# A change to a kernel

A Trainium2 kernel in Tile. Each change is traced through the code before it is run; then its result is given, and at the end why.

## The inputs

From the reference program:

~~~python
kernel_name = 'mk_gnn_preln_d1_gnn_r8_fca230'
_drawn_inputs = setup_inputs
def setup_inputs(seed: int=0):
    np.random.seed(seed)
    _w = jnp.asarray
    def _rec_inputs():
        import jax
        import jax.numpy as jnp
        _gk = jax.random.key(seed)
        x = -0.000202 + 1 * jax.random.normal(jax.random.fold_in(_gk, 1), (6250, 64), jnp.float32)
        _s = jax.random.randint(jax.random.fold_in(_gk, 2), (100000,), 0, 6250, jnp.int32)
        _d = jax.random.randint(jax.random.fold_in(_gk, 3), (100000,), 0, 6250, jnp.int32)
        _loop = jnp.arange(6250, dtype=jnp.int32)
        src = jnp.concatenate([_s, _d, _loop])
        dst = jnp.concatenate([_d, _s, _loop])
        _o = jnp.argsort(dst, stable=True)
        src = src[_o]
        dst = dst[_o]
        edge_attr_64 = -5.16925e-05 + 1.00005 * jax.random.normal(jax.random.fold_in(_gk, 11), (206250, 64), jnp.float32)
        return (x, src, dst, edge_attr_64)
    x, src, dst, edge_attr_64 = _rec_inputs()
    def _L0_gnn_setup():
        import jax, jax.numpy as jnp
        import numpy as np
        N_NODES = 12500
        N_EDGES = 200000
        D = 64
        key = jax.random.key(seed)
        ks = jax.random.split(key, 7)
        x = jax.random.normal(ks[0], (N_NODES, D), dtype=jnp.float32)
        edge_index = jax.random.randint(ks[1], (2, N_EDGES), 0, N_NODES, dtype=jnp.int64)
        edge_attr = jax.random.normal(ks[2], (N_EDGES, D), dtype=jnp.float32)
        s = 1.0 / np.sqrt(D)
        W1 = jax.random.normal(ks[3], (D, D), dtype=jnp.float32) * s
        b1 = jnp.zeros((D,), dtype=jnp.float32)
        W2 = jax.random.normal(ks[4], (D, D), dtype=jnp.float32) * s
        b2 = jnp.zeros((D,), dtype=jnp.float32)
        return {'x': x, 'edge_index': edge_index, 'edge_attr': edge_attr, 'W1': W1, 'b1': b1, 'W2': W2, 'b2': b2}
    _L0_gnn_all = _L0_gnn_setup()
    _L0_gnn_in = {k: v for k, v in _L0_gnn_all.items() if k in ('W1', 'b1', 'W2', 'b2')}
    del _L0_gnn_all
    return {'x': x, 'src': src, 'dst': dst, 'edge_attr_64': edge_attr_64, 'L0_gnn_W1': _L0_gnn_in['W1'], 'L0_gnn_b1': _L0_gnn_in['b1'], 'L0_gnn_W2': _L0_gnn_in['W2'], 'L0_gnn_b2': _L0_gnn_in['b2']}
def setup_inputs(seed=0):
    import zlib
    import numpy as np
    out = dict(_drawn_inputs(seed))
    spreads = {'L0_gnn_b1': (0.0, 0.8), 'L0_gnn_b2': (0.0, 0.8)}
    factors = {}
    for name, (base, spread) in spreads.items():
        noise = np.random.default_rng([zlib.crc32(name.encode()), seed]).standard_normal(out[name].shape)
        drawn = base * np.exp(spread * noise) if base else spread * noise
        out[name] = jnp.asarray(drawn.astype(out[name].dtype))
    for name, factor in factors.items():
        out[name] = (out[name] * factor).astype(out[name].dtype)
    return out
~~~

## The kernel

This version passes the check below. Parts that the changes do not touch are left out, as marked.

~~~python
from contextlib import ExitStack
import concourse.bass as bass
import concourse.tile as tile
from concourse import mybir
from concourse.bass import ds
from concourse.masks import make_identity
from concourse._compat import with_exitstack
F32 = mybir.dt.float32
I32 = mybir.dt.int32
I16 = mybir.dt.int16
BF16 = mybir.dt.bfloat16
F16 = mybir.dt.float16
# ... lines 13 to 16 left out
N, E, D = 6250, 206250, 64
P = 128
G = 6
GE = P * G
NG = E // GE
# ... lines 22 to 28 left out
CP = C + G
# ... lines 30 to 32 left out
NB = N // (P * R)
# ... lines 34 to 37 left out
H = 3
PP, RR = 128, 49
NP = PP * RR
assert (PP - 1) * RR < N <= NP
LASTR = N - (PP - 1) * RR
PARTS, BB = 24, 2
S = 32
J = P // S
assert PARTS * BB == RR - 1 and PP == P and PARTS % J == 0
Q = PARTS * S // P
XH = 25
CUTS = [0, 13, 25, 37, 49]
assert CUTS[-1] == RR and XH in CUTS
RAW = 3
# ... lines 52 to 66 stand in the diff
HALF_LAST = 2.0 ** -24 * (1 + 2.0 ** -9)
NUDGE, ODD = 0.12 * 2.0 ** -12, 0.35 * 2.0 ** -12
CHECKS = [NG // 4, NG // 2, 3 * NG // 4, NG - 12]
READY = [min(NG, -(-E * P * R * (c + 1) // (N * GE)) + 1) for c in range(NB)]
@with_exitstack
def kernel_body(
    ctx: ExitStack,
    tc: tile.TileContext,
# ... lines 75 to 84 left out
    out: bass.AP,
):
    nc = tc.nc
    ctx.enter_context(tc.manual_schedule())
    const = ctx.enter_context(tc.tile_pool(name="const", bufs=1))
    work = ctx.enter_context(tc.tile_pool(name="work", bufs=2))
    rank = ctx.enter_context(tc.tile_pool(name="rank", bufs=2))
    dram = ctx.enter_context(tc.tile_pool(name="dram", bufs=1, space=bass.MemoryType.DRAM))
# ... lines 93 to 99 stand in the diff
    assert (PP - 1) * RR + XH <= N
    xs = [lnp.tile([PP, n, D], F32, name=f"x{i}", bufs=1) for i, n in enumerate((XH, RR - XH))]
    def x_rows(r, n):
        i = r // XH
        return xs[i][:, r - i * XH:r - i * XH + n]
    eps_sb = const.tile([P, 1], F32, name="eps_sb")
    nc.vector.memset(eps_sb, EPS)
    def x_load(eng, p0, p1, r0, r1, n0):
        i = r0 // XH
        eng.dma_start(out=xs[i][p0:p1, r0 - i * XH:r1 - i * XH].rearrange("p r d -> p (r d)"),
                      in_=bass.AP(tensor=x.tensor, offset=x.offset + n0 * D,
                                  ap=[[RR * D, p1 - p0], [1, (r1 - r0) * D]]))
    low = 112
    x_load(nc.scalar, PP - 1, PP, XH, LASTR, (PP - 1) * RR + XH)
    x_load(nc.scalar, PP - 1, PP, LASTR, RR, 0)
# ... lines 115 to 128 left out
    w2_sb = const.tile([P, D], F32, name="w2_sb")
    b1_sb = const.tile([P, 1], F32, name="b1_sb")
    b2_sb = const.tile([P, D], F32, name="b2_sb")
    ident = lnp.tile([P, P], F32, name="ident", bufs=1)
    make_identity(nc, ident)
    slots = const.tile([P, W], F32, name="slots")
    nc.gpsimd.iota(slots, pattern=[[1, W]], base=1, channel_multiplier=0,
                   allow_small_or_imprecise_dtypes=True)
    ones = const.tile([P, P], F32, name="ones")
    nc.vector.memset(ones, 1.0)
    from0 = const.tile([P, S, H], F16, name="from0")
    nc.gpsimd.iota(from0, pattern=[[1, S], [0, H]], base=AMONG, channel_multiplier=0, allow_small_or_imprecise_dtypes=True)
    ident_b = const.tile([P, P], BF16, name="ident_b")
    nc.vector.tensor_copy(ident_b, ident)
    from_b = const.tile([P, PARTS, H], F16, name="from_b")
    nc.gpsimd.iota(from_b, pattern=[[1, PARTS], [0, H]], base=BIAS // STEP, channel_multiplier=0,
# ... lines 145 to 165 stand in the diff
    nodes_of = const.tile([P, BB + 1], F32, name="nodes_of")
    nc.gpsimd.iota(nodes_of, pattern=[[PP, BB + 1]], base=1, channel_multiplier=1, allow_small_or_imprecise_dtypes=True)
    hp = const.tile([PP, RR, 2, D], F16, name="hp")
    h_rows = dram.tile([NP, D], F32, name="h_rows")
    z = const.tile([P, N + W], F32, name="z")
    zero = const.tile([P, 1], F32, name="zero")
    nc.vector.memset(zero, 0.0)
    nc.vector.memset(z[:D, N:], 0.0)
    eas = [const.tile([P, 2, G, D], F32, name=f"ea{i}") for i in range(EAS)]
    xgs = [const.tile([P, 2, H, D], F32, name=f"xg{i}") for i in range(RING)]
    RAWS = (F0 + 1) // 2
    set_of = {g: (k, i) for k, gs in enumerate(GROUPS) for i, g in enumerate(gs)}
    set_of.update((g, (g // 2 - RAWS, g % 2)) for g in range(F0))
    def ring(ts, g):
        k, i = set_of[g]
        return ts[(k + RAWS) % len(ts)][:, i]
    raws = {}
    def rows_of(g):
        if g >= F0:
            return ring(xgs, g)
        if g not in raws:
            raws[g] = lnp.tile([P, G, D], F32, name="xr", bufs=F0)
        return raws[g]
    def attr_load(ea, g):
        if g < NG:
            nc.sync.dma_start(out=ea.rearrange("p j d -> p (j d)"),
                              in_=edge_attr[g * GE:(g + 1) * GE, :].rearrange("(p j) d -> p (j d)", j=G))
        else:
            nc.sync.dma_start(out=ea[:, G - CT:G - 1].rearrange("p j d -> p (j d)"),
                              in_=edge_attr[C * P:(C + TJ) * P, :].rearrange("(p j) d -> p (j d)", j=TJ))
# ... lines 196 to 212 stand in the diff
            gather(rows_of(g)[:, lo:], src_sb[:, g * G + lo:g * G + hi], hi - lo, x if g < RAW else h_rows, behind[lo:])
    def load(g, behind=()):
        attr_load(ring(eas, g), g)
        fetch(g, behind)
    def attr_set(k):
        gs = GROUPS[k]
        if len(gs) == 2 and gs[1] < NG:
            g = gs[0]
            nc.sync.dma_start(out=eas[(k + RAWS) % EAS].rearrange("p g j d -> p g (j d)"),
                              in_=edge_attr[g * GE:(g + 2) * GE, :].rearrange("(g p j) d -> p g (j d)", g=2, j=G))
        else:
# ... lines 224 to 232 stand in the diff
        load(g)
    tail_load(dst_sb, dst_tail)
    tail_load(src_sb, src_tail)
    part = const.tile([P, NCH, CC], F16, name="part")
    node = const.tile([P, NCH, CC], F16, name="node")
    assert PARTS <= S
    assert 3 * CC * max(to - c for c, to in zip(PLACED, PLACED[1:])) <= 2 * WB
    def in_all(t, n):
# ... lines 241 to 256 stand in the diff
        yield
        it = nc.vector.tensor_scalar(second, off, 1.0 / PARTS, (RR + 0.5) / PARTS - 0.5, op0=ALU.mult, op1=ALU.add)
        if c0 == 2:
            paces.append(it)
        yield
        nc.vector.scalar_tensor_tensor(node[:, c0:c1], second, float(PP), row, op0=ALU.mult, op1=ALU.add)
        yield
        nc.vector.tensor_scalar(third, second, float(BB), quarter[:, 0:1], op0=ALU.is_equal, op1=ALU.mult)
        yield
        nc.vector.scalar_tensor_tensor(off, second, float(-PARTS), off, op0=ALU.mult, op1=ALU.add)
        yield
# ... lines 268 to 274 stand in the diff
        ats[c] = rank.tile([P, RG, PARTS, H], F16, name="at")
        nc.vector.tensor_tensor(ats[c], over(part[:, c], PARTS), in_all(from_b, PARTS), ALU.is_equal)
    def rank_count(c):
        ps = psum.tile([P, RG, PARTS, H], F32, name="rows", bufs=1)
        at = ats[c]
        nc.tensor.matmul(ps, upper, at, start=True, stop=False)
        for d in range(1, H):
            last = nc.tensor.matmul(ps[:, :, :, d:], ones_b, at[:, :, :, :H - d], start=False, stop=(d == H - 1))
        if c < 3:
            beats.append(last)
        made[c] = ps
    def rank_of(c):
        ranks[c] = rank.tile([P, CC], F16, name="rank_of")
        with nc.allow_low_precision("a rank and AMONG make a whole number below 2048"):
# ... lines 289 to 298 stand in the diff
    def rank_marks(c):
        marks[c] = mark_rows[c % 2]
        nc.vector.tensor_tensor(marks[c][:, :, :PARTS], ats.pop(c), over(node[:, c], PARTS), ALU.mult)
    def rank_holds(c):
        holds[c] = rank.tile([P, RG, S, H], F16, name="holds", bufs=1)
        it = nc.vector.tensor_tensor(holds[c], over(ranks[c], S), in_all(from0, S), ALU.is_equal)
        if c == 0:
# ... lines 306 to 324 stand in the diff
        ps = psum.tile([n * S, 2, n * S], F32, name="rows", bufs=1)
        mk, oh = marks.pop(c), holds.pop(c)
        for u in range(2):
            for t in range(H):
                row = lambda a: a[:, u * n:(u + 1) * n, :, t].rearrange("p g s -> p (g s)")
                last = nc.tensor.matmul(ps[:, u], row(mk), row(oh), start=(t == 0), stop=(t == H - 1))
        if c < 2:
            beats.append(last)
        made[c] = ps
    def sourced(c):
        ps, n = made.pop(c), RG // 2
        col = rank.tile([PARTS, RG * S], I16, name="source")
        for i in range(n):
            nc.scalar.copy(col.rearrange("m (u i s) -> m u i s", u=2, s=S)[:, :, i],
                           ps[i * S:i * S + PARTS, :, i * S:(i + 1) * S])
        e, odd = divmod(c, 2)
        if not odd:
            lines[e] = dram.tile([SETS, PARTS, 4 * S], I16, name="source_row", bufs=3)
        u = odd * RG
        for to in (4, 6) if not odd else (8, 12):
            d, v, n = u // 4, u % 4 * S, (to - u) * S
# ... lines 346 to 352 stand in the diff
    def next_turn():
        turns_made[0] += 1
        return turns[turns_made[0] % 4]
    def ln_head(r, n):
        xv = x_rows(r, n)
        s = lnp.tile([PP, n], F32, name="ln_s")
        nc.vector.tensor_reduce(s, xv, AX.X, ALU.add)
        nc.vector.tensor_scalar_mul(s, s, 1.0 / D)
        nc.vector.tensor_tensor(xv, xv, s.unsqueeze(2).to_broadcast([PP, n, D]), ALU.subtract)
# ... lines 362 to 364 left out
    def ln_var(r, n, sq):
        v = lnp.tile([PP, n], F32, name="ln_v")
        nc.vector.tensor_reduce(v, sq, AX.X, ALU.add)
        nc.scalar.activation(v, v, AF.Sqrt, bias=eps_sb[:PP], scale=1.0 / D)
# ... lines 369 to 415 left out
    left = const.tile([P, CP], I16, name="left")
    flag = const.tile([1, 1], I32, name="flag")
    most = const.tile([P, len(CHECKS)], F32, name="most")
    def find_left(i):
# ... lines 420 to 424 left out
        nc.vector.scalar_tensor_tensor(lf, sl, float(W), lf, op0=ALU.is_gt, op1=ALU.add)
# ... lines 426 to 435 left out
        for c in range(-1, NB):
            to = READY[c + 1] + 1 if c + 1 < NB else NG + 1
# ... lines 438 to 440 left out
        nc.vector.tensor_tensor(done, base, done, ALU.is_lt)
        yield
        late = const.tile([1, 1], F32, name="late")
        nc.vector.tensor_reduce(late, done, AX.X, ALU.max)
        nc.vector.tensor_reduce(most[:, :1], most, AX.X, ALU.max)
        pf = psum.tile([P, R * D], F32, name="rows", bufs=1)
        nc.tensor.matmul(pf[0:1, 0:1], most[:, :1], ones[:, 0:1], start=True, stop=True)
        nc.vector.tensor_tensor(flag, late, pf[0:1, 0:1], ALU.add)
    starts = {}
    def starts_for(g):
        if 0 <= g <= NG and g not in starts:
            g -= g % RV
            n = min(RV, NG + 1 - g)
            _, vals = nc.values_load_multi_w_load_instructions(
                dst_sb[0:1, g * G:(g + n - 1) * G + 1:G], engines=(DVE,), min_val=0, max_val=N - 1,
# ... lines 456 to 470 stand in the diff
                                sources[d][:, :J * 4 * S], nodes_of[:, BB:], None, op0=ALU.is_equal)
        yield
        for b in range(BB):
            for m in (0, PARTS // 2):
                nc.vector.tensor_scalar(
                    found[d][:, b * PARTS + m:b * PARTS + m + PARTS // 2].rearrange("p m u s -> p (m u s)"),
                    sources[d][:, m * 4 * S:(m + PARTS // 2) * 4 * S], nodes_of[:, b:b + 1], None, op0=ALU.is_equal)
# ... lines 478 to 527 stand in the diff
        nc.vector.tensor_scalar_mul(s, s, 1.0 / D)
        it = nc.vector.tensor_tensor(xg, xg, s.unsqueeze(2).to_broadcast([P, G, D]), ALU.subtract)
        paces.append(it)
        sq = lnp.tile([P, G, D], F32, name="raw_sq")
        nc.scalar.activation(sq, xg, AF.Square)
        fill()
        v = work.tile([P, G], F32, name="raw_v")
        paces.append(nc.vector.tensor_reduce(v, sq, AX.X, ALU.add))
        nc.scalar.activation(v, v, AF.Sqrt, bias=eps_sb, scale=1.0 / D)
        fill()
        nc.vector.reciprocal(v, v)
        it = nc.vector.scalar_tensor_tensor(xg, xg, 0.0, v.unsqueeze(2).to_broadcast([P, G, D]),
                                       op0=ALU.max, op1=ALU.mult)
        paces.append(it)
    aggs, hots, msgs = {}, {}, {}
    def sum_into_z(g):
        at = starts[g]
        nc.vector.tensor_tensor(z[:, ds(at, W)], z[:, ds(at, W)], aggs.pop(g), ALU.add)
    def one_hot(gs):
        n = len(gs) * G
        g = gs[0]
        if g < F0 - 1:
            oh = lnp.tile([P, G, W], F32, name="oh_raw", bufs=F0)
        else:
            oh = work.tile([P, 2 * G, W], F32, name="oh", bufs=2)
        mine = slots if g < F0 else slots_in[set_of[g][0] % 2]
        it = nc.vector.tensor_tensor(
            oh[:, :n], slot[:, g * G:g * G + n].unsqueeze(2).to_broadcast([P, n, W]),
            mine.unsqueeze(1).to_broadcast([P, n, W]), ALU.is_equal)
        if g < F0:
            paces.append(it)
        for i, g in enumerate(gs):
            hots[g] = oh[:, i * G:(i + 1) * G]
    def first_messages(g):
        ea, xg = ring(eas, g), rows_of(g)
        if g < RAW:
            norm_edges(xg)
            nc.vector.tensor_tensor(ea, ea, xg, ALU.add)
        else:
# ... lines 567 to 599 stand in the diff
        nc.scalar.activation(msg, msg, AF.Relu)
        for i, g in enumerate(gs):
            msgs[g] = msg[:, i]
    def window_of(g):
        k, i = set_of[g]
        if k < -1:
            return pick_banks[1][i][:, 3 * P + (k + RAWS) * W:][:, :W]
        return pick_banks[k % 2][i][:, 3 * P:][:, :W]
    def window_sum(g):
        lo, oh, msg, pa = first_col(g), hots.pop(g), msgs.pop(g), window_of(g)
        for j in range(lo, G):
            i = (j - lo) % 2
            last = nc.tensor.matmul(pa[i * D:(i + 1) * D], msg[:, j, :], oh[:, j, :], start=(j < lo + 2), stop=(j >= G - 2))
        aggs[g] = pa
        return last
# ... lines 615 to 626 left out
    def hidden(c):
        p1 = psum.tile([P, P // 2 * R], F32, name="rows", bufs=1)
        xb = xbs.pop(c) if c in xbs else old_rows(c)
        h1 = work.tile([P, R, P // 2], F32, name="h1").rearrange("f r p -> f (r p)")
        for at, p0, p, r in parts_of(c):
            n0 = c * P * R + p0 * r
            nc.tensor.matmul(p1[at, :p * r], w1_sb, z[:, n0:n0 + p * r], start=True, stop=True)
        rows = slice(0, at.stop)
# ... lines 635 to 638 left out
        p2 = psum.tile([P, R * D], F32, name="rows", bufs=1) if bank is None else bank[:, :R * D]
        for at, p0, p, r in parts_of(c):
# ... lines 641 to 657 left out
    def blocks_behind(gs):
        for c in sorted(hid):
            res[c] = result(c, *hid.pop(c))
        for c in range(NB):
            if READY[c] in gs:
                hid[c] = hidden(c)
# ... lines 664 to 671 left out
    def groups_of(k):
        if k >= 0:
            return GROUPS[k]
        return [g for g in range(F0) if set_of[g][0] == k]
# ... lines 676 to 678 left out
    def is_set(k):
        return 0 <= k < KS
    searches = []
    def sums(k):
        for g in groups_of(k):
            last = window_sum(g)
        beats.append(last)
    def adds(k):
        for g in groups_of(k):
            sum_into_z(g)
            yield
    def weave(*steps):
        steps = [step for step in steps if step is not None]
        while steps:
            steps = [step for step in steps if next(step, True) is None]
    def counting(k, *steps):
        for step in steps:
            c, r = divmod(k + COUNTED[step], SETS)
            if r == 0 and 0 <= c < NCH:
                weave(step(c))
    def counted_by_columns(k):
        for step in (rank_of, rank_at, rank_marks, rank_holds, rank_fits):
            c, r = divmod(k + COUNTED[step], SETS)
            if r == 0 and 0 <= c < NCH:
                yield from step(c) or (None,)
    COUNTED = {rank_at: 13, rank_count: 11, rank_of: 10, rank_turn: 9,
               rank_turned: 9, rank_marks: 9, rank_holds: 9, rank_fits: 9, source: 8, sourced: 8}
    def searching(u):
        for c, to in zip(PLACED[2:], PLACED[3:]):
            if u == max(0, 2 * RG * (c // 2) - 60):
                searches.append(places(c, to))
# ... lines 710 to 729 stand in the diff
        searching(2 * k)
        yield
# ... lines 732 to 788 stand in the diff
        while split:
            if next(split[0], True) is None:
                return
            split.pop(0)
    slot = const.tile([P, CP], I16, name="slot")
    base = const.tile([1, NG + 1], F32, name="base")
    def bases():
        nc.vector.tensor_copy(dst_sb[0:1, C:C + 1], dst_sb[0:1, CP - CT:CP - CT + 1])
        nc.vector.tensor_copy(base, dst_sb[0:1, 0:C + 1:G])
        pb = psum.tile([P, P * R], F32, name="rows", bufs=1)
        nc.tensor.matmul(pb[:, :NG + 1], ones[0:1, :], base, start=True, stop=True)
        return pb
    def slots_of_edges(pb):
        it = nc.vector.scalar_tensor_tensor(
            slot[:, :C].rearrange("p (g j) -> p g j", j=G),
# ... lines 804 to 811 left out
    for _ in places(0, 2):
# ... lines 813 to 816 left out
    rows = []
    for r, to in quarters[2:]:
# ... lines 819 to 840 left out
    for _ in places(2, PLACED[2]):
# ... lines 842 to 847 left out
    for g in range(F0):
# ... lines 849 to 862 left out
        if g == 2:
            rank_turned(1)
            source(1)
        if g == 3:
            sourced(1)
            rank_at(2)
            rank_count(2)
        ln_turned()
        if g < len(rows):
            ln_turn(*rows[g])
        if g >= 1:
            beats.append(window_sum(g - 1))
        if g == 0:
            load(4, paces[1:5])
        if g == 1:
# ... lines 878 to 887 stand in the diff
                fetch(later, beats[-3:])
    while split:
        fill()
    for step in (rank_of, rank_marks, rank_holds, rank_fits, rank_turn, rank_turned, source, sourced):
        weave(step(2))
    rank_at(3)
    rank_count(3)
    weave(rank_of(3))
    rank_at(4)
    ln_stack.close()
    hot = ctx.enter_context(tc.tile_pool(name="hot", bufs=2))
    weave(find(0))
    source_load(1)
# ... lines 901 to 930 stand in the diff
            starts_for(g)
    sums(KS - 2)
    weave(adds(KS - 2))
    sums(KS - 1)
    for g in range(KS - 4, KS - 1):
        behind.extend(groups_of(g))
    blocks_behind(behind)
    for c in sorted(res):
        base_rows(c, res[c][1])
        store(c, *res.pop(c))
    weave(adds(KS - 1))
    ends = dict(hid)
    for c in range(NB):
        if READY[c] in groups_of(KS - 1):
# ... lines 945 to 957 left out
            pw = psum.tile([D, WB], F32, name="rows", bufs=1)
# ... lines 959 to 963 left out
    wide = hot.tile([P, PARTS * BB + J, 4, S], F16, name="found").rearrange("p m u s -> p (m u s)").bitcast(F32)[:, :WB]
    with tc.If(any_left > 0):
        nc.gpsimd.iota(wide, pattern=[[1, WB]], base=1, channel_multiplier=0, allow_small_or_imprecise_dtypes=True)
        with tc.For_i(0, NG, 1) as i:
# ... lines 968 to 971 left out
            ea = eas[0][:, 0]
# ... lines 973 to 977 left out
        ea = eas[0][:, 0]
# ... lines 979 to 987 left out
def kernel(x, src, dst, edge_attr_64, L0_gnn_W1, L0_gnn_b1, L0_gnn_W2, L0_gnn_b2):
# ... lines 989 to 1005 left out
    for name, a in ins.items():
        a = _np.ascontiguousarray(a)
        arrays[f"in_{name}_dram"] = a
        args.append(nc.dram_tensor(f"in_{name}_dram", a.shape, _mybir.dt.from_np(a.dtype), kind="ExternalInput").ap())
    for i, (shape, dtype) in enumerate(_OUTS):
        dt = _mybir.dt.from_np(_np.dtype(dtype))
        args.append(nc.dram_tensor(f"out_{i}_dram", shape, dt, kind="ExternalOutput").ap())
# ... lines 1013 to 1017 left out
~~~

## The check

Each version is built for the chip and then run in the instruction-level simulator with its race detector on. The run must end, and the outputs must be finite and agree with the reference within bounds. A version can fail by a data race, a semaphore race, a deadlock, NaN or inf, wrong values, a read of memory that it has not written, or a refusal by the build. The simulator fills memory that was never written with NaN and refuses most reads of bytes that still belong to an earlier tile. Tile gives a tile its slot at its first write; tiles of one tag take their slots in the order in which the code first writes them, while other ready work may be reordered; a deadlock over slots is found when the kernel is built.

## Change 1, to the kernel above

~~~diff
--- before.py
+++ after.py
@@ -52,15 +52,20 @@
 F0 = 5
 SETS = 3
 RG = 2 * SETS
-assert (NG + 1 - F0) % RG == 0 and SETS == 3
-GROUPS = [(g, g + 1) for g in range(F0, NG + 1, 2)]
+KINDS = [1, 0] * 3 + [1, 0, 1, 1] * 11
+assert F0 + sum(RG - one for one in KINDS) == NG + 1 and SETS == 3
+GROUPS = []
+g = F0
+for one in KINDS:
+    GROUPS += [(g, g + 1), (g + 2,), (g + 3, g + 4)] if one else [(g, g + 1), (g + 2, g + 3), (g + 4, g + 5)]
+    g += RG - one
 KS = len(GROUPS)
 KD = KS // 2
 WHOLE = [gs[0] for gs in GROUPS if len(gs) == 1]
 NCH = KS // SETS
 CC = SETS * 2 * H
 BIAS, STEP, AMONG = 4096, 512, 1024
-QW = Q // 2
+BEATS = 5
 PLACED = [0, 2, 6, 22, 38, NCH]
 RING, AHEAD, EAS = 11, 9, 4
 UP, FINE = 2.0 ** 12, 2.0 ** 11
@@ -93,7 +98,7 @@
     psum = ctx.enter_context(tc.tile_pool(name="psum", bufs=2, space=bass.MemoryType.PSUM))
     src_sb = const.tile([P, CP], I32, name="src_sb")
     dst_sb = const.tile([P, CP], I32, name="dst_sb")
-    FIRST = (F0 + 2 * RG) * G
+    FIRST = GROUPS[2 * SETS][0] * G
     nc.sync.dma_start(out=src_sb[:, :FIRST], in_=src_main[:, :FIRST])
     ln_stack = ExitStack()
     lnp = ln_stack.enter_context(tc.tile_pool(name="ln", bufs=2))
@@ -145,21 +150,25 @@
                    allow_small_or_imprecise_dtypes=True)
     ident_h = const.tile([P, P], F16, name="ident_h")
     nc.vector.tensor_copy(ident_h, ident)
+    join = const.tile([P, D], F16, name="join")
+    weigh_sign = const.tile([P, D], F16, name="weigh_sign")
+    weigh_last = const.tile([P, D], F16, name="weigh_last")
+    nc.vector.scalar_tensor_tensor(join, ident[:, :D], FINE, ident[:, D:], op0=ALU.mult, op1=ALU.add)
+    for t, by in ((weigh_sign, 2 * FINE), (weigh_last, -FINE * HALF_LAST)):
+        nc.vector.tensor_scalar_mul(t, ident[:, :D], by)
     ones_b = const.tile([P, P], F16, name="ones_b")
     nc.vector.memset(ones_b, 1.0)
-    weigh_high = const.tile([P, P], F16, name="weigh_high")
-    weigh_sign = const.tile([P, P], F16, name="weigh_sign")
-    weigh_last = const.tile([P, P], F16, name="weigh_last")
-    for t, by in ((weigh_high, FINE), (weigh_sign, 2 * FINE), (weigh_last, -FINE * HALF_LAST)):
-        nc.vector.tensor_scalar_mul(t, ident, by)
     upper = const.tile([P, P], F16, name="upper")
     nc.gpsimd.affine_select(out=upper, in_=ones_b, compare_op=ALU.is_gt, fill=0.0, base=0,
                             pattern=[[1, P]], channel_multiplier=-1)
     nc.vector.scalar_tensor_tensor(upper, ident_h, float(AMONG), upper, op0=ALU.mult, op1=ALU.add)
     ids = const.tile([P, Q], F32, name="ids")
     for j in range(J):
-        nc.gpsimd.iota(ids[j * S:(j + 1) * S], pattern=[[STEP * J, Q]], base=BIAS + STEP * j + AMONG,
+        nc.gpsimd.iota(ids[j * S:(j + 1) * S], pattern=[[STEP * J, Q]], base=BIAS + AMONG,
                        channel_multiplier=1, allow_small_or_imprecise_dtypes=True)
+    shift = const.tile([P, J, H], F16, name="shift")
+    for j in range(J):
+        nc.vector.memset(shift[:, j], float(-STEP * j))
     quarter = const.tile([P, 1], F32, name="quarter")
     for j in range(J):
         nc.vector.memset(quarter[j * S:(j + 1) * S], float(j))
@@ -196,17 +205,22 @@
             nc.sync.dma_start(out=ea[:, G - 1, :], in_=edge_attr[E - P:, :])
     beats, paces = [], []
     beat = mybir.DependencyInfo(mybir.DependencyClass.Sync, mybir.DependencyReason.ANTI)
+    gathers = [0]
     def gather(xg, idx, n, rows, behind=()):
         for j in range(n):
             it = nc.gpsimd.indirect_dma_start(
                 out=xg[:, j, :], out_offset=None, in_=rows[:, :],
                 in_offset=bass.IndirectOffsetOnAxis(ap=idx[:, j:j + 1], axis=0))
+            gathers[0] += 1
+            if gathers[0] % 2 == 0:
+                for _ in range(8):
+                    nc.gpsimd.engine_nop()
             if j >= n - len(behind):
                 tc.add_manual_dep(it.ins, behind[j - n + len(behind)].ins.name, beat, reason="pace")
     def first_col(g):
         return 0 if g < NG else G - CT
     def pool_cols(g):
-        return G if g < F0 else G - H
+        return G if g < F0 else 0 if g in WHOLE else G - H
     def fetch(g, behind=()):
         lo, hi = first_col(g), pool_cols(g)
         if hi:
@@ -224,9 +238,12 @@
             for g in gs:
                 attr_load(ring(eas, g), g)
     pending = [(g, j) for k in range(AHEAD, KS) for g in GROUPS[k] for j in range(first_col(g), pool_cols(g))]
+    columns, gates = len(pending), [0, 0]
     def fetch_next(k, behind):
-        if pending:
-            assert k < set_of[pending[0][0]][0] < k + RING
+        gates[0] += 1
+        if pending and gates[0] * columns > gates[1] * BEATS * (KS - AHEAD - 1) and set_of[pending[0][0]][0] < k + RING:
+            gates[1] += 1
+            assert k < set_of[pending[0][0]][0]
             g, j = pending.pop(0)
             gather(rows_of(g)[:, j:], src_sb[:, g * G + j:], 1, h_rows, [behind])
     for g in range(RAW):
@@ -241,16 +258,33 @@
         return t[:, :n].unsqueeze(1).to_broadcast([P, RG, n, H])
     def over(t, n):
         return t.rearrange("p (g j) -> p g j", j=H).unsqueeze(2).to_broadcast([P, RG, n, H])
+    def stretches(t_sb, c0, c1):
+        parts, c = [], c0
+        while c < c1:
+            n = 1
+            while KINDS[c] and c + n < c1 and KINDS[c + n]:
+                n += 1
+            size = RG - KINDS[c]
+            g0 = GROUPS[c * SETS][0]
+            t = t_sb[:, g0 * G:(g0 + n * size) * G].rearrange("p (e g j) -> p e g j", g=size, j=G)
+            to = slice(c - c0, c - c0 + n)
+            if KINDS[c]:
+                parts += [(t[:, :, 0:2, G - H:], to, slice(0, 2)),
+                          (t[:, :, 2:3].rearrange("p e o (g j) -> p e (o g) j", j=H), to, slice(2, 4)),
+                          (t[:, :, 3:5, G - H:], to, slice(4, RG))]
+            else:
+                parts += [(t[:, :, :, G - H:], to, slice(0, RG))]
+            c += n
+        return parts
     def places(c0, c1):
         n = c1 - c0
         held = [work.tile([P, WB], F32, name="ow").bitcast(I16) for _ in range(2)]
         def at(i):
             return held[i // 3][:, i % 3 * n * CC:][:, :n * CC].rearrange("p (c s) -> p c s", s=CC)
         own, off, row, second, third = at(0), at(1), at(3), at(4), at(5).bitcast(F16)
-        g0 = F0 + c0 * RG
-        nc.vector.tensor_copy(own.rearrange("p c (g j) -> p (c g) j", j=H),
-                              src_sb[:, g0 * G:(g0 + n * RG) * G].rearrange("p (g j) -> p g j", j=G)[:, :, G - H:])
-        yield
+        for src, to, gs in stretches(src_sb, c0, c1):
+            nc.vector.tensor_copy(own.rearrange("p c (g j) -> p c g j", j=H)[:, to, gs], src)
+            yield
         nc.vector.tensor_scalar(row, own, 1.0 / RR, 0.5 / RR + 0.5, op0=ALU.mult, op1=ALU.add)
         yield
         nc.vector.scalar_tensor_tensor(off, row, float(-RR), own, op0=ALU.mult, op1=ALU.add)
@@ -268,7 +302,7 @@
         it = nc.vector.scalar_tensor_tensor(part[:, c0:c1], off, float(RR + BIAS // STEP), third, op0=ALU.add, op1=ALU.add)
         if c0 == 2:
             paces.append(it)
-    spot_rows = dram.tile([NCH * CC, P], BF16, name="spot_rows")
+    spot_rows = dram.tile([NCH * J * CC, P], BF16, name="spot_rows")
     made = {}
     ats, marks, holds, ranks, spot_i = {}, {}, {}, {}, {}
     def rank_at(c):
@@ -289,10 +323,14 @@
             nc.vector.tensor_reduce(ranks[c].rearrange("p (g j) -> p g j", j=H),
                                     made.pop(c).rearrange("p g m j -> p g j m"), AX.X, ALU.max)
         yield
-        spot_i[c] = rank.tile([P, CC], I16, name="spot_i")
-        it = nc.vector.scalar_tensor_tensor(spot_i[c], part[:, c], float(STEP), ranks[c], op0=ALU.mult, op1=ALU.add)
+        spot = rank.tile([P, CC], I16, name="spot")
+        it = nc.vector.scalar_tensor_tensor(spot, part[:, c], float(STEP), ranks[c], op0=ALU.mult, op1=ALU.add)
         if c == 0:
             paces.append(it)
+        yield
+        spot_i[c] = rank.tile([P, RG, J, H], I16, name="spot_i")
+        nc.vector.tensor_tensor(spot_i[c], spot.rearrange("p (g j) -> p g j", j=H).unsqueeze(2).to_broadcast([P, RG, J, H]),
+                                shift.unsqueeze(1).to_broadcast([P, RG, J, H]), ALU.add)
     mark_rows = [const.tile([P, RG, S, H], F16, name=f"marks{i}") for i in range(2)]
     for t in mark_rows:
         nc.vector.memset(t, 0.0)
@@ -306,19 +344,24 @@
             paces.append(it)
     def rank_fits(c):
         rk = ranks.pop(c).rearrange("p (g j) -> p g j", j=H)
-        g0 = F0 + c * RG
-        mine = slot[:, g0 * G:(g0 + RG) * G].rearrange("p (g j) -> p g j", j=G)[:, :, G - H:]
-        nc.vector.scalar_tensor_tensor(mine, rk, float(AMONG + S), mine, op0=ALU.is_lt, op1=ALU.mult)
-        yield
+        pieces = ((0, 2, G - H), (2, 4, 0), (4, RG, G - H)) if len(GROUPS[c * SETS + 1]) == 1 else ((0, RG, G - H),)
+        for u, to, c0 in pieces:
+            g = GROUPS[c * SETS + u // 2][0]
+            if c0:
+                mine = slot[:, g * G:(g + to - u) * G].rearrange("p (g j) -> p g j", j=G)[:, :, c0:]
+            else:
+                mine = slot[:, g * G:(g + 1) * G].rearrange("p (g j) -> p g j", j=H)
+            nc.vector.scalar_tensor_tensor(mine, rk[:, u:to], float(AMONG + S), mine, op0=ALU.is_lt, op1=ALU.mult)
+            yield
     def rank_turn(c):
-        turned = psum.tile([CC, P], BF16, name="rows", bufs=1)
-        nc.tensor.transpose(turned, spot_i.pop(c).bitcast(BF16), ident_b)
+        turned = psum.tile([J * CC, P], BF16, name="rows", bufs=1)
+        nc.tensor.transpose(turned, spot_i.pop(c).rearrange("p g v j -> p (g v j)").bitcast(BF16), ident_b)
         made[c] = turned
     def rank_turned(c):
         turned = made.pop(c)
-        sp = rank.tile([CC, P], BF16, name="sp")
+        sp = rank.tile([J * CC, P], BF16, name="sp")
         nc.scalar.copy(sp, turned)
-        nc.sync.dma_start(out=spot_rows[c * CC:(c + 1) * CC, :], in_=sp)
+        nc.sync.dma_start(out=spot_rows[c * J * CC:(c + 1) * J * CC, :], in_=sp)
     lines = {}
     def source(c):
         n = RG // 2
@@ -346,7 +389,8 @@
             nc.sync.dma_start(out=lines[e][d, :, v:v + n], in_=col[:, (u - odd * RG) * S:][:, :n])
             u = to
     half_banks = [psum.tile([P, 512], F32, name=f"half{i}", bufs=1) for i in range(3)]
-    pick_banks = [[psum.tile([P, 512], F32, name=f"pick{i}{j}", bufs=1) for j in range(2)] for i in range(2)]
+    pick = psum.tile([P, 4, 512], F32, name="pick", bufs=1)
+    pick_banks = [[pick[:, 2 * i + j] for j in range(2)] for i in range(2)]
     turns = [pick_banks[0][0], pick_banks[0][1], half_banks[1], half_banks[2]]
     turns_made = [0]
     slots_in = [banks[0][:, 512 - W:] for banks in pick_banks]
@@ -456,15 +500,17 @@
                 skip_runtime_bounds_check_because="dst holds numbers of nodes")
             for k, v in enumerate(vals):
                 starts[g + k] = v
-    backs, sources, spots, found, picked, halves = {}, {}, {}, {}, {}, [0]
+    backs, sources, spots, found, halves = {}, {}, {}, {}, [0]
     def source_load(d):
         sources[d] = rank.tile([P, PARTS * 4 * S], I16, name="sources", bufs=2)
         nc.sync.dma_start(out=sources[d], in_=lines[d // SETS][d % SETS].rearrange("(o m) s -> o (m s)", o=1)
                           .to_broadcast([P, PARTS * 4 * S]))
     def spot_load(d):
-        spots[d] = rank.tile([P, 4 * H * P], BF16, name="spots", bufs=1)
-        nc.sync.dma_start(out=spots[d], in_=spot_rows[d * 4 * H:(d + 1) * 4 * H, :]
-                          .rearrange("(o t) s -> o (t s)", o=1).to_broadcast([P, 4 * H * P]))
+        spots[d] = rank.tile([P, J * H * P], BF16, name="spots", bufs=1)
+        n = J * H
+        for u in range(4):
+            nc.sync.dma_start(out=spots[d][u * S:(u + 1) * S], in_=spot_rows[(4 * d + u) * n:(4 * d + u + 1) * n, :]
+                              .rearrange("(o t) s -> o (t s)", o=1).to_broadcast([S, n * P]))
     def find(d):
         found[d] = hot.tile([P, PARTS * BB + J, 4, S], F16, name="found")
         nc.vector.tensor_scalar(found[d][:, BB * PARTS:].rearrange("p m u s -> p (m u s)"),
@@ -478,50 +524,37 @@
                 yield
         sources.pop(d)
     def back(d):
-        backs[d] = hot.tile([P, QW, 2, 4 * H, P], F16, name="backs")
-        for q in range(QW):
-            for w in range(2):
-                nc.vector.tensor_scalar(backs[d][:, q, w].rearrange("p t s -> p (t s)"), spots[d].bitcast(I16),
-                                        ids[:, w * QW + q:w * QW + q + 1], None, op0=ALU.is_equal)
-                yield
+        backs[d] = hot.tile([P, Q, J, H * P], F16, name="backs")
+        for q in range(Q):
+            nc.vector.tensor_scalar(backs[d][:, q].rearrange("p v e -> p (v e)"), spots[d].bitcast(I16),
+                                    ids[:, q:q + 1], None, op0=ALU.is_equal)
+            yield
         spots.pop(d)
-    across, turned = {}, {}
+    across = {}
     def next_half():
         halves[0] += 1
         return half_banks[halves[0] % 3]
     def across_of(d, q):
         ps = next_half()
         if q == 0:
-            nc.tensor.matmul(ps, hp[:, RR - 1].rearrange("p t d -> p (t d)"),
-                             found[d][:, BB * PARTS:].rearrange("p m u s -> p (m u s)"), start=True, stop=False)
-        for j in range(J):
-            m = q * J + j
-            for b in range(BB):
-                last = nc.tensor.matmul(ps[:, j * P:(j + 1) * P], hp[:, b * PARTS + m].rearrange("p t d -> p (t d)"),
-                                        found[d][:, b * PARTS + m].rearrange("p u s -> p (u s)"),
-                                        start=(b == 0 and q > 0), stop=(b == BB - 1 and (q > 0 or j == J - 1)))
+            across[d] = hot.tile([P, PARTS, P], F16, name="across")
+        rows = [q * J + j for j in range(J)]
+        for j, m in enumerate(rows):
+            blocks = [(b * PARTS + m, b * PARTS + m) for b in range(BB)]
+            if q == 0:
+                blocks.append((BB * PARTS + j, RR - 1))
+            for i, (block, r) in enumerate(blocks):
+                last = nc.tensor.matmul(ps[:, j * P:(j + 1) * P], found[d][:, block].rearrange("p u s -> p (u s)"),
+                                        hp[:, r].rearrange("p t d -> p (t d)"), start=(i == 0), stop=(i == len(blocks) - 1))
         beats.append(last)
-        across[d, q] = hot.tile([P, 4, J, S], F16, name="across", bufs=3)
-        nc.scalar.copy(across[d, q].rearrange("p u j s -> p j u s"), ps.rearrange("p (j u s) -> p j u s", j=J, u=4))
-    def turn_of(d, q):
-        ps, ac = next_half(), across.pop((d, q))
+        nc.scalar.copy(across[d][:, q * J:(q + 1) * J].rearrange("p m f -> p (m f)"), ps)
+        return last
+    def picks(d, m):
         for u in range(4):
-            last = nc.tensor.matmul(ps[:, u * P:(u + 1) * P], ac[:, u].rearrange("p j s -> p (j s)"), ident_h,
-                                    start=True, stop=True)
-        turned[d, q] = ps
+            mine = slice(u * S, (u + 1) * S)
+            last = nc.tensor.matmul(pick[:, u, :H * P], across[d][mine, m], backs[d][mine, m // J, m % J],
+                                    start=(m == 0), stop=(m == PARTS - 1))
         return last
-    def turn_out(d, q):
-        if q == 0:
-            picked[d] = hot.tile([P, Q, 4, 2 * D], F16, name="picked")
-        nc.scalar.copy(picked[d][:, q].rearrange("p u d -> p (u d)"), turned.pop((d, q)))
-    def pick(k, i, t):
-        d, u = k // 2, k % 2 * 2 + i
-        ps = pick_banks[k % 2][i][:, :2 * H * D].rearrange("p (w t d) -> p w t d", w=2, t=H)
-        for q in range(Q):
-            it = nc.tensor.matmul(ps[:, :, t], backs[d][:, q % QW, q // QW, u * H + t, :],
-                                  picked[d][:, q, u].rearrange("p (w d) -> p w d", w=2), start=(q == 0), stop=(q == Q - 1))
-            if (u * H + t) % 2 == q // QW and q % QW == QW - 1:
-                fetch_next(k, it)
     def norm_edges(xg):
         s = work.tile([P, G], F32, name="raw_s")
         nc.vector.tensor_reduce(s, xg, AX.X, ALU.add)
@@ -567,33 +600,38 @@
             add_attr(ea, xg, ea)
         nc.scalar.activation(ea, ea, AF.Relu)
         msgs[g] = ea
-    fetched = {}
-    def picks_of(k, i):
-        return pick_banks[k % 2][i][:, :2 * H * D].rearrange("p (w s) -> p w s", w=2)
-    def decode_parts(k, i):
-        if i == 0:
-            fetched[k] = (work.tile([P, 2, 2, H * D], F16, name="both", bufs=1),
-                          work.tile([P, 2, H * D], F16, name="minus", bufs=1))
-        both, minus = fetched[k]
-        nc.scalar.copy(both[:, i], picks_of(k, i))
-        nc.scalar.activation(minus[:, i], both[:, i, 0], AF.Relu, scale=-1.0)
-    def decode_sum(k, i):
-        both, minus = fetched[k]
-        terms = (weigh_high, both[:, i, 0]), (ident_h, both[:, i, 1]), (weigh_sign, minus[:, i]), (weigh_last, minus[:, i])
-        for j, (weights, rows) in enumerate(terms):
-            nc.tensor.matmul(picks_of(k, i)[:, 0], weights, rows, start=(j == 0), stop=(j == len(terms) - 1))
-    def decode(k):
+    fetched, decoded = {}, {}
+    def decode_parts(k):
+        i = k % 2 * 2
+        both = work.tile([P, 2, H * P], F16, name="both")
+        nc.scalar.copy(both, pick[:, i:i + 2, :H * P])
+        fetched[k] = both
+    def decode_minus(k):
+        minus = work.tile([P, 2, H * P], F16, name="minus", bufs=1)
+        nc.scalar.activation(minus, fetched[k], AF.Relu, scale=-1.0)
+        fetched[k] = fetched[k], minus
+    def decode_sum(k):
+        both, minus = fetched.pop(k)
+        decoded[k] = ps = next_half()
+        for i in range(2):
+            for j in range(H):
+                to = ps[:, (i * H + j) * D:(i * H + j + 1) * D]
+                terms = (both, join), (minus, weigh_sign), (minus, weigh_last)
+                for n, (rows, weights) in enumerate(terms):
+                    last = nc.tensor.matmul(to, rows[:, i, j * P:(j + 1) * P], weights, start=(n == 0), stop=(n == len(terms) - 1))
+        return last
+    def decode_add(k):
         n = len(GROUPS[k])
-        ea, xg = eas[(k + RAWS) % EAS][:, :n], xgs[(k + RAWS) % RING]
+        ea = eas[(k + RAWS) % EAS][:, :n]
         to = ea[:, :, G - H:] if n == 2 else ea[:, 0].rearrange("p (i j) d -> p i j d", i=2)
-        for i in range(2):
-            one = to[:, i].rearrange("p j d -> p (j d)")
-            nc.vector.scalar_tensor_tensor(one, picks_of(k, i)[:, 0], 1.0 / (UP * FINE), one, op0=ALU.mult, op1=ALU.add)
-            yield
-        if n == 2:
-            nc.vector.scalar_tensor_tensor(ea[:, :, :G - H].rearrange("p g j d -> p g (j d)"), xg.rearrange("p g j d -> p g (j d)"),
-                                           1.0 / UP, ea[:, :, :G - H].rearrange("p g j d -> p g (j d)"), op0=ALU.mult, op1=ALU.add)
-            yield
+        to = to.rearrange("p i j d -> p i (j d)")
+        nc.vector.scalar_tensor_tensor(to, decoded.pop(k)[:, :2 * H * D].rearrange("p (i s) -> p i s", i=2),
+                                       1.0 / (UP * FINE), to, op0=ALU.mult, op1=ALU.add)
+    def xg_add(k):
+        if len(GROUPS[k]) == 2:
+            ea, xg = eas[(k + RAWS) % EAS], xgs[(k + RAWS) % RING]
+            to = ea[:, :, :G - H].rearrange("p g j d -> p g (j d)")
+            nc.vector.scalar_tensor_tensor(to, xg.rearrange("p g j d -> p g (j d)"), 1.0 / UP, to, op0=ALU.mult, op1=ALU.add)
     def messages(k):
         gs = GROUPS[k]
         msg = eas[(k + RAWS) % EAS][:, :len(gs)]
@@ -710,20 +748,6 @@
         for _ in range(2 if u < 2 * RG else 1):
             if searches and next(searches[0], True):
                 searches.pop(0)
-    def across_at(a):
-        if a < KD * Q:
-            across_of(*divmod(a, Q))
-    def turn_at(a):
-        if a < KD * Q:
-            turn_of(*divmod(a, Q))
-            turn_out(*divmod(a, Q))
-    def banked_steps(k):
-        if k:
-            yield from decode(k - 1)
-            one_hot(GROUPS[k - 1])
-            yield
-        if k > 1:
-            yield from adds(k - 3)
     def other_steps(k):
         for g in groups_of(k - 2):
             starts_for(g)
@@ -732,57 +756,98 @@
         blocks_out()
         yield
         searching(2 * k + 1)
-    def compares(k):
-        d, odd = divmod(k, 2)
-        if not odd and d + 2 < KD:
-            yield from find(d + 2)
-        if odd and d + 1 < KD:
-            yield from back(d + 1)
     behind = []
-    def both_units(k):
-        d, odd = divmod(k, 2)
-        compared, others = compares(k), other_steps(k)
+    def counts(k):
+        counting(k, source, rank_turn)
+        counting(k, sourced, rank_turned)
+        if k % SETS == 2:
+            blocks_behind(behind)
+            behind.clear()
+    def more_counts(k):
+        counting(k, rank_count)
+        if k % SETS == 0:
+            blocks_behind(behind)
+            behind.clear()
+    def summed(k):
+        if k >= -1:
+            sums(k)
+        if is_set(k + EAS):
+            attr_set(k + EAS)
+    def weaving(*steps):
+        steps = [step for step in steps if step is not None]
+        while steps:
+            left = []
+            for step in steps:
+                if next(step, True) is None:
+                    left.append(step)
+                    yield
+            steps = left
+    def half_of_picks(d, half):
+        n = PARTS // 4
+        for i in range(2):
+            for m in range((2 * half + i) * n, (2 * half + i + 1) * n):
+                last = picks(d, m)
+            fetch_next(2 * d, last)
+    def across_next(d, q):
+        if d + 1 < KD:
+            return across_of(d + 1, q)
+    def both_sets(d):
+        k, l = 2 * d, 2 * d + 1
+        behind.extend(groups_of(k - 4))
+        if d:
+            decode_add(k - 1)
+            one_hot(GROUPS[k - 1])
+            messages(k - 2)
+            weave(adds(k - 3))
+        half_of_picks(d, 0)
+        if d:
+            messages(k - 1)
+        last = across_next(d, 0)
+        if last:
+            fetch_next(k, last)
+        counts(k)
+        weave(find(d + 2) if d + 2 < KD else None, counted_by_columns(k), other_steps(k))
+        if d + 3 < KD:
+            source_load(d + 3)
+        half_of_picks(d, 1)
+        xg_add(k)
+        decode_parts(k)
+        decode_minus(k)
+        across_next(d, 1)
+        last = across_next(d, 2)
+        decode_parts(l)
+        more_counts(k)
+        backward = back(d + 1) if d + 1 < KD else iter(())
         for _ in range(3):
-            next(compared, None)
-            next(others, None)
-        if not odd and d + 3 < KD:
-            source_load(d + 3)
-        if odd and d + 2 < KD:
+            next(backward, None)
+        summed(k - 2)
+        at = decode_sum(k)
+        decode_minus(l)
+        if last:
+            fetch_next(l, last)
+        fetch_next(l, at)
+        behind.extend(groups_of(l - 4))
+        last = across_next(d, 3)
+        if last:
+            fetch_next(l, last)
+        decode_add(k)
+        one_hot(GROUPS[k])
+        if d:
+            weave(adds(k - 2))
+        xg_add(l)
+        counts(l)
+        summed(l - 2)
+        at = decode_sum(l)
+        fetch_next(l, at)
+        across_next(d, 4)
+        last = across_next(d, 5)
+        if last:
+            fetch_next(l, last)
+        more_counts(l)
+        weave(backward, counted_by_columns(l), other_steps(l))
+        if d + 2 < KD:
             spot_load(d + 2)
-        weave(compared, counted_by_columns(k), others)
-        behind.extend(groups_of(k - 4))
-        for s in range(3):
-            turn_at(3 * k + 6 + s)
-            across_at(3 * k + 8 + s)
-            if s == 0:
-                if k:
-                    decode_parts(k - 1, 1)
-                counting(k, source, rank_turn)
-            if s == 1:
-                if k > 1:
-                    messages(k - 2)
-                counting(k, sourced, rank_turned)
-                if k % SETS == 2:
-                    blocks_behind(behind)
-                    behind.clear()
-            if s == 2:
-                counting(k, rank_count)
-                if k % SETS == 0:
-                    blocks_behind(behind)
-                    behind.clear()
-                if k:
-                    sums(k - 2)
-                if is_set(k + EAS - 2):
-                    attr_set(k + EAS - 2)
-            for t in range(2):
-                pick(k, *divmod(2 * s + t, H))
-            if s < 2 and k:
-                decode_sum(k - 1, s)
-            if s == 1:
-                weave(banked_steps(k))
-            if s == 2:
-                decode_parts(k, 0)
-        for g in GROUPS[k]:
+        for g in GROUPS[k] + GROUPS[l]:
             if g in CHECKS:
                 searches.append(find_left(CHECKS.index(g)))
     def fill():
@@ -878,10 +943,10 @@
             load(5, paces[5:8])
             load(6, paces[8:11])
         if g == 2:
-            load(7, paces[11:14])
-            load(8, paces[14:17])
+            load(7)
+            fetch(8, paces[11:14])
         if g == 3:
-            fetch(9, beats[-3:])
+            fetch(9, paces[14:17])
             fetch(10, beats[-3:])
         if g == 4:
             for later in range(11, GROUPS[AHEAD][0]):
@@ -901,30 +966,22 @@
     weave(back(0))
     for q in range(Q):
         across_of(0, q)
-        if q:
-            turn_at(q - 1)
     spot_load(1)
     weave(find(1))
-    turn_at(Q - 1)
-    across_at(Q)
-    across_at(Q + 1)
     source_load(2)
     for to in slots_in:
         nc.vector.tensor_copy(to, slots)
     weave(adds(-3))
     weave(adds(-2))
-    for k in range(KS):
-        both_units(k)
+    for d in range(KD):
+        both_sets(d)
     assert not searches and not pending
     any_left = nc.values_load(flag[0:1, 0:1], min_val=0, max_val=P * N)
     xbs[NB] = old_rows(NB)
-    decode_sum(KS - 1, 0)
-    decode_parts(KS - 1, 1)
-    decode_sum(KS - 1, 1)
-    decoded, summed = decode(KS - 1), adds(KS - 3)
+    decode_add(KS - 1)
+    one_hot(GROUPS[KS - 1])
+    weave(adds(KS - 3))
     messages(KS - 2)
-    one_hot(GROUPS[KS - 1])
-    weave(decoded, summed)
     messages(KS - 1)
     for k in (KS - 2, KS - 1):
         for g in groups_of(k):
~~~

### Trace

1. The hunks, in order.
 - Constants: `KINDS`, mixed `GROUPS` with one-group sets, `BEATS`; `QW` goes.
 - `FIRST` follows `GROUPS[2 * SETS][0]`.
 - `join`, narrower `weigh_*`, new `ids` base, `shift`.
 - `gather` adds `engine_nop`; `pool_cols` gives 0 for `WHOLE`; `fetch_next` is gated.
 - `stretches`; `places` copies `own` piecewise, one `yield` per piece.
 - `spot_rows` and `spot_i` grow by J; `rank_fits` works in pieces; `rank_turn` has 72 rows.
 - `pick` becomes one PSUM tile of four banks.
 - `spot_load`, `back`, `across_of`, `picks`: a new dataflow, without `turned` and `picked`.
 - `decode_*`, `xg_add` replace the old decode.
 - `both_sets` replaces `both_units`, with counting steps reordered.
 - Prologue loads and epilogue are rearranged.

2. Counts. `KINDS` has 6 + 44 = 50 entries and 36 ones. NG = 206250 // 768 = 268. The assert reads 5 + 300 − 36 = 269 = NG + 1, which holds. KS = 150, NCH = 50, KD = 75, CC = 18. `PLACED` is [0, 2, 6, 22, 38, 50]. `FIRST` is 16 · 6 = 96 columns, and `places(0, 2)` uses groups 5 to 15, inside it.

3. Does `fetch_next` drain `pending` without tripping its assert? Sets 9 to 149 hold 34 singles and 107 pairs, so 107 · 6 − 2 = 640 columns. There are 10 calls per d up to 73 and 6 at d = 74: 746 calls. The gate passes when `gates[0] * 640 > gates[1] * 700`, so the last pop is near call 699. The lead of the popped set over k begins at 9, falls to 6 at set 24 and later rises to 10, below RING = 11. The refilled set s has s − 11 < k, whose `xg_add` has been emitted. Closed by `set_of[pending[0][0]][0] < k + RING`.

4. PSUM. `half` 3, `pick` 4, `rows` 1 make 8 banks. `picks` uses 32-row tiles, each u with its own bank `pick[:, u, :H * P]`, so different row tiles never share a bank; the Trainium skill's PSUM page warns of exactly that sharing. A `start=True` clears bits over the whole bank, on the 32-partition quadrants that it writes, and keeps data, by the same page. Between the two halves of picks no `window_sum` is emitted: `summed(k - 2)` stands after `decode_parts(l)`, and `adds(k - 3)` stands before the next picks. Half banks: `decode_sum(l)`, then two `across_next`, then `decode_add` at the head of the next d before the third `next_half`. The rotation holds.

5. Arithmetic. `join[f, d]` is FINE at f = d and 1 at f = d + 64; `weigh_sign` and `weigh_last` take only the high rows. `both` is [features, edges] as lhsT, giving edges by D. Spots hold 512·m + BIAS + AMONG + s − 512·v, and with m = 4q + v this equals `ids[:, q]`. `spot_load` takes rows (4d+u)·12 onwards, matching the (g v j) order of `rank_turn`. The encoding agrees.

6. Edge rings. `load(7)` writes `eas[0][:, 0]` after `window_sum(0)`. Groups 8 and 9 get attributes from `summed(-2)`, which runs `attr_set(2)` into `eas[1]`, whose groups 2 and 3 were summed in the prologue. The `oh` ring of two holds k−2 and k−1 until `summed(k - 2)`. `minus` with one buffer is freed by `decode_sum(k)` before `decode_minus(l)`. These close.

7. The one-buffer tag `rows` in the new order. `rank_count(c)` is emitted at k ≡ 1 mod 3 and read by `rank_of(c)` at k ≡ 2. Before the change `counted_by_columns(k)` came ahead of `blocks_behind`. Now `counts(k)` runs `blocks_behind` when `k % SETS == 2`, ahead of `counted_by_columns(k)`. So `hidden` or `result` may want `rows` while the count is unread. PE would wait for a later DVE reduce, and that is a cycle if a DVE instruction inside `result` or `hidden` stands first. Lines 635 to 657, which decide this, are left out; the hazard stays possible.

8. How long does `places(6, 22)` now take? It was one copy plus `row`, `off`, `second`, `node`, `third`, `off`, then `part`: eight `next` calls. Now `for src, to, gs in stretches(src_sb, c0, c1)` yields once per piece. KINDS[6:22] is [1,0,1,1] four times. The runs of ones are {6}, {8–10}, {12–14}, {16–18}, {20,21}: five runs of three pieces, 15. The zeros 7, 11, 15, 19 add 4. That is 19 yields, then six more, so `nc.vector.scalar_tensor_tensor(part[:, c0:c1], ...)` runs on the 26th `next`.

9. Who advances it? `searching(u)` appends it at `u == max(0, 2 * RG * (c // 2) - 60)`, which for c = 6 is max(0, 36 − 60) = 0. Each call does `for _ in range(2 if u < 2 * RG else 1)`, and each k makes two calls, `searching(2 * k)` and `searching(2 * k + 1)`.
 - k = 0 (u = 0, 1): 4 steps.
 - k = 4: 20 steps in all.
 - k = 5 (u = 10, 11): 24.
 - k = 6 (u = 12, 13): 26, and only here is `part[:, 6:22]` written.

10. Who reads it first? `COUNTED[rank_at]` is 13, and `divmod(5 + 13, 3)` is (6, 0). So `rank_at(6)` runs in `counted_by_columns(5)`, in both_sets(2), whose `weave(backward, counted_by_columns(l), other_steps(l))` gives the generator at most 24 steps. It reads `over(part[:, c], PARTS)` with c = 6. Could another writer have covered column 6? The prologue runs `places(0, 2)` and `places(2, PLACED[2])`, which end at column 5, and `part` is a const tile without memset among the printed lines. With no earlier write to these bytes there is no dependency for Tile to wait on. The read meets bytes never written. The old eight steps ended by u = 3, which is how the previous order held.

11. Do the later chunks repeat this? c = 22 starts at u = 72, k = 36, at one step per u; `rank_at(22)` is at k = 53, leaving about 34 steps for roughly 26. `places(38, 50)` also has room. Only the first search is late.

12. Weighing. The read of `part[:, 6]` at k = 5 ahead of its write at k = 6 follows from the trace order alone and is independent of engine timing. The `rows` order of step 7 would first matter at a block's turn, and as a build-time deadlock it could show earlier, but it rests on lines not printed. The forecast is a read of memory never written.

Verdict before the run: it reads memory that it has not written, or goes out of bounds (chance of passing: 6 in 100).

### Result

The version read memory that it had not written, or went out of bounds.

~~~text
RuntimeError: Attempt to read data for sbuf tensor part_298 (id: 53) accessed memory that's uninitialized
~~~

## Trying a fix

Steps 8 to 10 found this fault: the uninitialized `part_298` is `part`, whose column 6 `rank_at(6)` reads at k = 5 after at most 24 of 26 steps. A faster `searching` must finish `places` first, leaving the prologue's use of `places` alone.

~~~diff
--- before.py
+++ after.py
@@ -746,5 +746,5 @@
             if u == max(0, 2 * RG * (c // 2) - 60):
                 searches.append(places(c, to))
-        for _ in range(2 if u < 2 * RG else 1):
+        for _ in range(3 if u < 2 * RG else 2 if u < 2 * KD else 1):
             if searches and next(searches[0], True):
                 searches.pop(0)
~~~

Three steps per call give 30 by the end of k = 4, above the 26 needed. Check group 67 lies in set 34, so its `find_left` is queued ahead of `places(22, 38)`; two steps per call give both 68 steps before k = 53, where step 11 counted 34. The last chunk needs 22 of 34. The closing check keeps its pace, so its `rows` matmul does not move. A second fault in the new pick or decode order remains the main risk. Chance of passing: 66 in 100.

The patched version passed the check.

The run confirms the order for these inputs in the simulator; the patched version was not run on a chip. The patch cures the fault: `part[:, 6:22]` is written before `rank_at(6)`. It gives up some spreading of search steps for u below 150. The two-step stretch was not tested alone, so its need is not proven; it allows for a `find_left` of unprinted length. The count still hangs on `KINDS`; an assert in `counted_by_columns` that the column is placed would tie them.

## Why change 1 failed

The rule comes from the code: emission order decides, and a read emitted before its write has no producer to wait on. Before the change `places` copied `own` in one step for any chunk, all its sets being pairs, so eight `next` calls sufficed, ending at u = 3; that protected the same read.

On a chip (not run) `ats[6]` would compare stale bytes, giving wrong counts and marks: harm, by the code.

The trace in hindsight. Steps 8 to 10 decided it, and their counts hold.

Step 7 rested on left-out lines. Its `rows` doubt is settled for build and simulator: the failing version built, since the message is a runtime error, and the patched version keeps that order of `blocks_behind` and passed.

Step 11 did not count `find_left(0)`, which stands ahead of `places(22, 38)` in the queue. Its length is left out, so "leaving about 34 steps for roughly 26" is not proven, and neither is "Only the first search is late". The patched version doubles the calls' steps there, so its pass does not settle that point for the failing version.

To carry over. When a paced generator gains yields, recount its steps to the write that a consumer reads, together with the steps of what stands ahead of it in the queue, against the point at which that consumer is emitted. Do so for each chunk and, where the number of yields depends on a build-time table, with the real table.
